# A change to a kernel

A Trainium2 kernel in raw Bass for eight cores. Each change is traced through the code before it is run; then its result is given, and at the end why.

## The inputs

From the reference program:

~~~python
kernel_name = 'mk_early_fusion_d1_tok_img256_r4_07d63d'
~~~

The reference program's inputs, by name, type and shape, before any split over the cores:

~~~text
x: float32 [8, 1, 1024, 64]
txt: float32 [8, 512, 64]
L0_tok_d_gamma_batched: float32 [1024, 1024]
L0_tok_Wq: float32 [64, 64]
L0_tok_bq: float32 [64]
L0_tok_Wk: float32 [64, 64]
L0_tok_bk: float32 [64]
L0_tok_Wv: float32 [64, 64]
L0_tok_bv: float32 [64]
L0_tok_Wo: float32 [64, 64]
L0_tok_bo: float32 [64]
L0_tok_prelu_a: float32 []
L0_attn_fw_norm: float32 [64]
L0_attn_fw_in_proj: float32 [256, 64]
L0_attn_fw_conv_w: float32 [128, 4]
L0_attn_fw_conv_b: float32 [128]
L0_attn_fw_x_proj: float32 [36, 128]
L0_attn_fw_dt_w: float32 [128, 4]
L0_attn_fw_dt_b: float32 [128]
L0_attn_fw_A_log: float32 [128, 16]
L0_attn_fw_D: float32 [128]
L0_attn_fw_out_proj: float32 [64, 128]
L0_attn_bw_norm: float32 [64]
L0_attn_bw_in_proj: float32 [256, 64]
L0_attn_bw_conv_w: float32 [128, 4]
L0_attn_bw_conv_b: float32 [128]
L0_attn_bw_x_proj: float32 [36, 128]
L0_attn_bw_dt_w: float32 [128, 4]
L0_attn_bw_dt_b: float32 [128]
L0_attn_bw_A_log: float32 [128, 16]
L0_attn_bw_D: float32 [128]
L0_attn_bw_out_proj: float32 [64, 128]
L0_ffn_attention_mask: float32 [8, 1, 1, 1024]
L0_ffn_wr: float32 [64, 1]
L0_ffn_br: float32 [1]
L0_ffn_w1: float32 [64, 256]
L0_ffn_b1: float32 [256]
L0_ffn_w2: float32 [256, 64]
L0_ffn_b2: float32 [64]
~~~

## The kernel

This version passes the check below. Parts that the changes do not touch are left out, as marked.

~~~python
from contextlib import ExitStack
import concourse.bass as bass
import concourse.mybir as mybir
from concourse.alu_op_type import AluOpType as ALU
F32 = mybir.dt.float32
BF16 = mybir.dt.bfloat16
ACT = mybir.ActivationFunctionType
AX_X = mybir.AxisListType.X
NCORES = 8
P = 128
DM = 64
TI, TX = 1024, 512
L = TI + TX
NT, NI = L // P, TI // P
DI = 128
NS = 16
RK = 4
CH = 512
NC = L // CH
TC = CH // P
HID = 4 * DM
KK = L // 2 - 1
EPS = 1e-5
TAPS = 4
UNITS = [(1, 2), (0, 0), (0, 1), (1, 1), (0, 2), (1, 0)]
NU = len(UNITS)
NORM_ORDER = [2, 0, 1]
FINAL_ORDER = [1, 2, 0]
HID_BANKS = [(0, 1), (2, 4), (0, 1)]
TPC, NSTRIP, PAIRS = 16, 4, 8
FIRST_ROWS = 96
PACK_FIRST = [("x_t", TI), ("w_qq", 2 * DM), ("w_kk", 2 * DM), ("w_v", DM)]
PACK_MIX = [("w_o2", DM), ("b_o", DM), ("slope", 1), ("ident", P)]
PACK_SSM = [("in_x", 2 * DI), ("conv_w", 2 * 2 * DI), ("norm", 2), ("in_z", 2 * DI), ("bc", 2 * 2 * NS),
            ("out_w", 2 * DM), ("a_log", 2 * TPC), ("conv_b", 2),
            ("dt_b", 2), ("skip_d", 2), ("fold", 32), ("gather", 4 * 32)]
PACK_DT = [("xp_dt", 2 * DI), ("dt_w", 2 * DI)]
PACK_FFN = [("w_1", HID), ("b_1", 2), ("w_2", 2 * P), ("b_2", 1), ("w_r", DM), ("b_r", 1), ("before", P), ("threshold", NT)]
PACKS = [("mix", PACK_MIX, P), ("ssm", PACK_SSM, P), ("dt", PACK_DT, RK), ("ffn", PACK_FFN, P)]
def width(pack):
    return sum(n for _, n in pack)
def at_least(eng, sem, value):
    if value > 0:
        eng.wait_ge(sem, value)
def build(nc, T, out):
    with ExitStack() as ctx:
        def sb(name, shape, dt=F32):
            return ctx.enter_context(nc.sbuf_tensor(name, shape, dt))
        def sem(name):
            return ctx.enter_context(nc.semaphore(name))
        psum = ctx.enter_context(nc.psum_tensor("psum", [P, 8, 512], F32))
        bank = [psum[:, i, :] for i in range(8)]
        W = {}
        packs = {}
        for pname, pack, _ in PACKS:
# ... lines 56 to 60 left out
        ident = W["ident"]
# ... lines 62 to 91 left out
        xc = sb("xc", [P, 2, L])
# ... lines 93 to 106 left out
        def carve(flat, *sizes):
            at = [sum(sizes[:i]) for i in range(len(sizes))]
            return [flat[:, o:o + n] for o, n in zip(at, sizes)]
        hid, y_t = carve(gamma[:, :, :, :].rearrange("p h s t -> p (h s t)"), 2 * L, L // 2)
        w_row = x_pair[:, 0:L]
        hid = hid.rearrange("p (g t) -> p g t", g=2)
        higher = states[:, 0:NT * L // 2].bitcast(BF16).rearrange("p (j t) -> p j t", j=NT)
        xl, sq3 = (b[:, :, :, :].rearrange("p c t d -> p (c t) d") for b in (x_mid, x_sq))
        x_sum, y_out = (b.rearrange("p (t d) -> p t d", t=NT) for b in
                        carve(x_rms[:, :, :, :, :].rearrange("p c t a d -> p (c t a d)"), *[NT * DM] * 2))
        stat3 = sb("stat3", [P, 12, NT])
        WT, Q, DOT = 4, 6, 8
        row_sum = sb("row_sum", [P, 3, NT])
# ... lines 120 to 122 left out
        dt_in, ffn_in = sem("dt_weights_in"), sem("ffn_weights_in")
# ... lines 124 to 147 left out
        dl_mm, du_mm = sem("delta_spread"), sem("du_spread")
        decay_done, drive_done = sem("decay_done"), sem("drive_done")
        u_in, u_driven = [[sem(f"{n}{i}") for i in range(2)] for n in ("u_spread", "pool_drive_done")]
        scanned, part_done, state_added = sem("scanned"), sem("c_product"), sem("state_added")
        skip_mm, gated, out_mm, added = sem("skip_multiplied"), sem("gated"), sem("out_multiplied"), sem("out_added")
        ones_row = sem("row_of_ones")
        n3 = sem("norm3_step")
        n3_log, n3_exp = sem("norm3_log"), sem("norm3_exp")
        x_summed = sem("x_summed")
        turned3, xt_copied = sem("turned3"), sem("xl_turned_copied")
        row_mm, row_copied = sem("weight_row_multiplied"), sem("weight_row_copied")
        hid_mm, hid_done = sem("hidden_multiplied"), sem("hidden_done")
        ffn_mm, y_t_done = sem("ffn_multiplied"), sem("ffn_out_copied")
        last_part = sem("last_c_product")
        compared, ranked = sem("compared"), sem("ranked")
        y_turned, final, out_ready, out_stored = sem("y_turned"), sem("final_step"), sem("out_ready"), sem("out_stored")
        block = ctx.enter_context(nc.Block())
        def tiles(c):
            return slice(TC * c, TC * (c + 1))
        def cols(c):
            return slice(CH * c, CH * (c + 1))
        def over(ap, n):
            t = ap.shape[1]
            return ap.rearrange("p (t o) -> p t o", o=1).to_broadcast([P, t, n])
        def pair(u, j):
            return PAIRS * u + j
        def pool_pairs(u):
            return (4, 7) if u < NU - 1 else (4,)
        def by_pool(J):
            return J % PAIRS in pool_pairs(J // PAIRS)
        def own(J):
            return sum(not by_pool(k) for k in range(J))
        def own_back(J, n):
            mine = [k for k in range(J) if not by_pool(k)]
            return mine[-n] if len(mine) >= n else None
        def unit_before(u):
            d, c = UNITS[u]
            before = c - 1 if d == 0 else c + 1
            return UNITS.index((d, before)) if 0 <= before < NC else None
        def chunk_ready(c):
            return NORM_ORDER.index(c) + 1
        def needs(d, c):
            other = c - 1 if d == 0 else c + 1
            return max(chunk_ready(x) for x in (c, other) if 0 <= x < NC)
        TURN_BANK = {2: 5, 0: 7, 1: 7}
        PIECES = [*((j, j, NT) for j in (TC, TC + 1)), *((j, TC, NT) for j in range(TC)),
                  *((j, j, NT) for j in range(TC + 2, NT)), *((j, j, TC) for j in range(TC))]
        ROW_BANK = [7, 7, 6]
        PRELU_OPS, LN_OPS, N3_OPS = 3, 14, 15
        DL_BANK, DU_BANK, Y_BANK, SIDE = 0, 4, bank[6], bank[7]
        LAST_OUT = bank[5]
        @block.sync
        def _(sp):
            sp.dma_start(front[0:FIRST_ROWS, 0:first_w], T["first"]).then_inc(x_in, 16)
            for i in range(8):
                hh, s = i // 4, 2 * (i % 4)
                sp.dma_start(gamma[:, hh, s:s + 2, :],
                             T["gamma_t"][s * P:(s + 2) * P, cols(hh)].rearrange("(s p) t -> p s t", p=P))\
                    .then_inc(gamma_in[i], 16)
            sp.dma_start(packs["ffn"][:, :], T["pack_ffn"]).then_inc(ffn_in, 16)
            def spread_u(u):
                for slot, j in enumerate(pool_pairs(u)):
                    sp.wait_ge(du_done, u + 1)
                    at_least(sp, scanned, 2 * pair(u - 1, j) + 2)
                    for i in range(2):
                        k = 2 * j + i
                        o = 32 * (k % NSTRIP) + 8 * (k // NSTRIP)
                        sp.dma_start(u_drive[:, slot, i, :],
                                     du[o:o + 8, u % 2, :].rearrange("p (o t) -> p o t", o=1).to_broadcast([8, NS, CH]))\
                            .then_inc(u_in[slot], 16)
            for u in range(NU):
                spread_u(u)
            for lo, up, ready, value in ((TC, NT, final, 8), (0, TC, out_ready, 1)):
                sp.wait_ge(ready, value)
                sp.dma_start(out[lo * P:up * P, :].rearrange("(t p) d -> p t d", p=P), y_out[:, lo:up, :])\
                    .then_inc(out_stored, 16)
            sp.wait_ge(out_stored, 32)
        @block.gpsimd
        def _(pool):
            g_ = nc.gpsimd
            g_.memset(x_pair[:, :], 0.0)
            g_.memset(zero_b[:, :], 0.0)
            g_.memset(ones_b[:, :], 1.0).then_inc(pool_fills, 1)
            g_.memset(zeros[:, :], 0.0).then_inc(zeros_set, 1)
            def finish_delta(u):
                pool.wait_ge(slog_done, u + 1)
                pool.wait_ge(relu_done, u + 1)
                g_.tensor_tensor(delta[:, u % 2, :], delta[:, u % 2, :], soft[:, :], ALU.add).then_inc(delta_done, 1)
            def delta_x(u):
                d, c = UNITS[u]
                pool.wait_ge(delta_done, u + 1)
                pool.wait_ge(silu_done, u + 1)
                at_least(pool, du_mm, 2 * own(pair(u - 1, 0)))
                for slot in range(2):
                    at_least(pool, u_in[slot], 32 * (u - 1))
                g_.tensor_tensor(du[:, u % 2, :], delta[:, u % 2, :], xc[:, d, cols(c)], ALU.mult).then_inc(du_done, 1)
            def c_product(u, j):
                J, (d, _) = pair(u, j), UNITS[u]
                pool.wait_ge(scanned, 2 * J + 2)
                pool.wait_ge(c_copied, u + 1)
                at_least(pool, state_added, 2 * (J - 3))
                if J == 0:
                    pool.wait_ge(ret_mm, 2 * NI)
                    pool.wait_ge(ln, LN_OPS * 2 + 7)
                if J == 1:
                    pool.wait_ge(ln, LN_OPS * 3)
                if u == NU - 2 and j == 6:
                    pool.wait_ge(n3, 8)
                if u == NU - 1 and j == 0:
                    pool.wait_ge(n3, N3_OPS)
                if u == NU - 1 and j == 4:
                    pool.wait_ge(n3, N3_OPS + 8)
                if u == NU - 1 and j == 5:
                    pool.wait_ge(n3, 2 * N3_OPS)
                g_.tensor_tensor(y_part[:, J % 4, :, :], h[d][:, 2 * j:2 * j + 2, :],
                                 c_all[:, u % 2, :].rearrange("p (o t) -> p o t", o=1).to_broadcast([P, 2, CH]),
                                 ALU.mult).then_inc(part_done, 1)
            def half_c_product(u, j):
                J, (d, _) = pair(u, j), UNITS[u]
                pool.wait_ge(scanned, 2 * J + 1)
                pool.wait_ge(state_added, 2 * (J - 3))
                g_.tensor_tensor(y_part[:, J % 4, 0, :], h[d][:, 2 * j, :], c_all[:, u % 2, :], ALU.mult).then_inc(part_done, 1)
            def drive_product(u, slot):
                pool.wait_ge(u_in[slot], 32 * (u + 1))
                pool.wait_ge(b_copied, u + 1)
                o = u_drive[:, slot, :, :]
                g_.tensor_tensor(o, o, b_all[:, u % 2, :].rearrange("p (o t) -> p o t", o=1).to_broadcast([P, 2, CH]),
                                 ALU.mult).then_inc(u_driven[slot], 1)
            finish_delta(0)
            delta_x(0)
            for u in range(NU):
                for j in range(PAIRS):
                    if pair(u, j) < NU * PAIRS - 1:
                        c_product(u, j)
                    else:
                        half_c_product(u, j)
                    if u == 0 and j == 0:
                        g_.memset(xl_t[:, :], 1.0).then_inc(ones_row, 1)
                    if j == 3 and u + 1 < NU:
                        finish_delta(u + 1)
                    if j == 4 and u + 1 < NU:
                        delta_x(u + 1)
                    if j == 1:
                        drive_product(u, 0)
                    if j == 4 and len(pool_pairs(u)) > 1:
                        drive_product(u, 1)
            for m, c in enumerate(FINAL_ORDER):
                pool.wait_ge(n3, N3_OPS * (m + 1))
                g_.tensor_tensor(x_sum[:, tiles(c), :], resid[:, tiles(c), :], xl[:, tiles(c), :], ALU.add).then_inc(x_summed, 1)
            pool.wait_ge(x_summed, NC)
            pool.wait_ge(final, 6)
            g_.tensor_tensor(y_out[:, 0:TC, :], y_out[:, 0:TC, :], x_sum[:, 0:TC, :], ALU.add).then_inc(out_ready, 1)
        @block.scalar
        def _(act):
            a = nc.scalar
            act.dma_start(resid[:, NI:NT, :], T["txt"].rearrange("(t p) d -> p t d", p=P)).then_inc(txt_in, 16)
            act.dma_start(packs["mix"][:, :], T["pack_mix"]).then_inc(mix_in, 16)
            act.dma_start(packs["dt"][0:RK, :], T["pack_dt"]).then_inc(dt_in, 16)
            act.dma_start(packs["ssm"][:, :], T["pack_ssm"]).then_inc(ssm_in, 16)
            nc.scalar.preload_act_table_set("natural_log_exp_and_others")
            def keys():
                act.wait_ge(k_mm, 1)
                a.activation(k_ext[:, cols(0)], bank[2][:, :], ACT.Copy).then_inc(k_copied, 1)
            def queries(i):
                act.wait_ge(q_mm, i + 1)
                a.activation(q_ext[:, cols(i)], bank[i][:, :], ACT.Copy).then_inc(q_copied, 1)
            def values():
                act.wait_ge(v_mm, 1)
                a.activation(v_all[:, :, :], bank[4][:, :].rearrange("p (s d) -> p s d", s=NI), ACT.Copy).then_inc(v_copied, 1)
            def retained(hh):
                act.wait_ge(ret_mm, NI * (hh + 1))
                a.activation(r_t[:, hh, :], bank[4 + hh][:, :], ACT.Copy).then_inc(ret_copied, 1)
            def root(c):
                n = chunk_ready(c) - 1
                act.wait_ge(ln, LN_OPS * n + 7)
                a.activation(stat[:, c, LOG:LOG + 2, :], stat[:, c, VE:VE + 2, :], ACT.Ln).then_inc(ln_log, 1)
                act.wait_ge(ln_log, n + 1)
                a.activation(stat[:, c, R0:R0 + 2, :], stat[:, c, LOG:LOG + 2, :], ACT.Exp, scale=-0.5).then_inc(ln_exp, 1)
            def normed(c):
                n = chunk_ready(c) - 1
                act.wait_ge(xn_turned, n + 1)
                a.activation(x_pair[0:DM, 3 + CH * c:3 + CH * (c + 1)], bank[TURN_BANK[c]][0:DM, :], ACT.Copy)
                a.activation(x_pair[DM:P, 2 + CH * c:2 + CH * (c + 1)], bank[TURN_BANK[c]][DM:P, :], ACT.Copy).then_inc(xn_copied, 1)
            def silu_x(u, source):
                d, c = UNITS[u]
                act.wait_ge(conv_mm, u + 1)
                a.activation(xc[:, d, cols(c)], source[:, :], ACT.Silu, bias=W["conv_b"][:, d:d + 1]).then_inc(silu_done, 1)
            def z_copy(u):
                d, c = UNITS[u]
                act.wait_ge(z_mm, u + 1)
                a.activation(sz[:, d, cols(c)], SIDE[:, :], ACT.Copy).then_inc(z_copied, 1)
            def session(u):
                d, c = UNITS[u]
                nc.scalar.preload_act_table_set("silu_and_others")
                silu_x(u, SIDE)
                act.wait_ge(z_copied, u)
                a.activation(sz[:, d, cols(c)], sz[:, d, cols(c)], ACT.Silu).then_inc(z_done, 1)
                nc.scalar.preload_act_table_set("natural_log_exp_and_others")
            def raw(u):
                d, _ = UNITS[u]
                act.wait_ge(raw_mm, u + 1)
                at_least(act, delta_done, u)
                a.activation(soft[:, :], SIDE[:, :], ACT.Abs, bias=W["dt_b"][:, d:d + 1]).then_inc(abs_done, 1)
                at_least(act, du_done, u - 1)
                at_least(act, dl_mm, 2 * pair(u - 1, 0))
                a.activation(delta[:, u % 2, :], SIDE[:, :], ACT.Relu, bias=W["dt_b"][:, d:d + 1]).then_inc(relu_done, 1)
            def softplus(u):
                act.wait_ge(abs_done, u + 1)
                a.activation(soft[:, :], soft[:, :], ACT.Exp, scale=-1.0).then_inc(sexp_done, 1)
                act.wait_ge(sexp_done, u + 1)
                a.activation(soft[:, :], soft[:, :], ACT.Ln, bias=1.0).then_inc(slog_done, 1)
            def b_copy(u):
                act.wait_ge(rep_mm, u + 1)
                at_least(act, drive_done, own(pair(u - 1, 0)))
                for slot in range(2):
                    at_least(act, u_driven[slot], u - 1)
                a.activation(b_all[:, u % 2, :], SIDE[:, :], ACT.Copy).then_inc(b_copied, 1)
            def c_copy(u):
                act.wait_ge(c_mm, u + 1)
                at_least(act, part_done, pair(u - 1, 0))
                a.activation(c_all[:, u % 2, :], SIDE[:, :], ACT.Copy).then_inc(c_copied, 1)
            def decays(J):
                u, j = divmod(J, PAIRS)
                d, _ = UNITS[u]
                for i in range(2):
                    act.wait_ge(dl_mm, 2 * J + i + 1)
                    o, n = bank[DL_BANK + 2 * (J % 2) + i], d * TPC + 2 * j + i
                    a.activation(o[:, :], o[:, :], ACT.Exp, scale=a_neg[:, n:n + 1]).then_inc(decay_done, 1)
# ... lines 376 to 383 left out
            a.activation(pick[:, :, :], W["fold"].rearrange("p (m o) -> p m o", o=1).to_broadcast([P, 32, NS]),
                         ACT.Copy).then_inc(pick_done, 1)
            for d in (1, 0):
                for k in range(2):
                    o = (2 * d + k) * NS
                    a.activation(bc_w[:, d, k, :].rearrange("p (o n) -> p o n", o=8),
                                 W["bc"][:, o:o + NS].rearrange("p (o n) -> p o n", o=1).to_broadcast([P, 8, NS]),
                                 ACT.Copy).then_inc(pick_done, 1)
            a.activation(a_neg[:, :], W["a_log"], ACT.Exp).then_inc(a_exp, 1)
            act.wait_ge(prep_mm, 1)
            a.activation(delta_w[:, :, :], SIDE[:, 0:2 * DI].rearrange("p (d c) -> p d c", d=2), ACT.Copy).then_inc(prep_a, 1)
            nc.scalar.preload_act_table_set("silu_and_others")
            silu_x(0, Y_BANK)
            d, c = UNITS[0]
            act.wait_ge(z_mm, 1)
            a.activation(sz[:, d, cols(c)], SIDE[:, :], ACT.Silu).then_inc(z_done, 1)
            raw(0)
            nc.scalar.preload_act_table_set("natural_log_exp_and_others")
# ... lines 402 to 409 left out
            decays(1)
            normed(0)
            z_copy(1)
            def root3(m):
                c = FINAL_ORDER[m]
                act.wait_ge(n3, N3_OPS * m + 6)
                a.activation(stat3[:, LOG, tiles(c)], stat3[:, VE, tiles(c)], ACT.Ln).then_inc(n3_log, 1)
                act.wait_ge(n3_log, m + 1)
                a.activation(stat3[:, R0, tiles(c)], stat3[:, LOG, tiles(c)], ACT.Exp, scale=-0.5).then_inc(n3_exp, 1)
            def turned(m):
                c = FINAL_ORDER[m]
                act.wait_ge(turned3, m + 1)
                act.wait_ge(ones_row, 1)
                for odd in range(2):
                    a.activation(xl_t[0:DM, cols(c)].rearrange("p (t o q) -> p t o q", o=2, q=P)[:, :, odd, :],
                                 SIDE[DM * odd:DM * (odd + 1), 0:2 * P].rearrange("p (t q) -> p t q", q=P),
                                 ACT.Copy).then_inc(xt_copied, 1)
            def weight_row(m):
                act.wait_ge(row_mm, m + 1)
                a.activation(w_row[:, cols(FINAL_ORDER[m])], bank[ROW_BANK[m]][:, :], ACT.Copy).then_inc(row_copied, 1)
            for u in range(NU):
                for j in range(PAIRS):
                    if u == NU - 2 and j == 7:
                        root3(0)
                    if u == NU - 1 and j == 5:
                        root3(1)
                    if u == 0 and j == 0:
                        root(1)
                    if pair(u, j) + 2 < NU * PAIRS:
                        decays(pair(u, j) + 2)
                    if u + 1 < NU:
# ... lines 441 to 461 left out
                        turned(1)
            def hidden(m):
                for hg in range(2):
                    act.wait_ge(hid_mm, 2 * m + hg + 1)
                    a.activation(hid[:, hg, cols(FINAL_ORDER[m])], bank[HID_BANKS[m][hg]][:, :], ACT.Gelu_apprx_tanh,
                                 bias=W["b_1"][:, hg:hg + 1]).then_inc(hid_done, 1)
            def ffn_out(m):
                c = FINAL_ORDER[m]
                act.wait_ge(ffn_mm, m + 1)
                for odd in range(2):
                    rows = slice(DM * odd, DM * (odd + 1))
                    last = a.activation(y_t[rows, c * 256:(c + 1) * 256].rearrange("p (t q) -> p t q", q=P),
                                        bank[HID_BANKS[m][0]][rows, :].rearrange("p (t o q) -> p t o q", o=2, q=P)[:, :, odd, :],
                                        ACT.Identity, bias=W["b_2"][rows, 0:1])
                last.then_inc(y_t_done, 1)
            root3(2)
            nc.scalar.preload_act_table_set("gelu_apprx_tanh_and_others")
            hidden(0)
            weight_row(2)
            turned(2)
            hidden(1)
            ffn_out(0)
            hidden(2)
            ffn_out(1)
            ffn_out(2)
        @block.tensor
        def _(pe):
            t_ = nc.tensor
            def mm(o, lhsT, rhs, start=True, stop=True, **kw):
                return t_.matmul(o, lhsT, rhs, start=start, stop=stop, **kw)
            def score(p):
                hh, s = divmod(2 * p, NI)
                pe.wait_ge(gamma_in[p], 16)
                at_least(pe, sc_mixed, p - 1)
                for i in range(2):
                    rows = slice(DM * i, DM * i + DM)
                    mm(bank[2 * (p % 2) + i][:, :], k_ext[rows, (s + i) * P:(s + i + 1) * P], q_ext[rows, cols(hh)])\
                        .then_inc(sc_mm, 1)
            def retain(p):
                hh, s = divmod(2 * p, NI)
                pe.wait_ge(sc_mixed, p + 1)
                for i in range(2):
                    mm(bank[4 + hh][DM * i:DM * i + DM, :], v_all[:, s + i, :], mixed[:, 2 * (p % 2) + i, :],
                       start=s == 0, stop=s == NI - 2).then_inc(ret_mm, 1)
            def mixer_out(hh):
                pe.wait_ge(ret_copied, hh + 1)
                pe.wait_ge(silu_done, 1)
                o = 256 * hh
                for i in range(TC):
                    last = mm(Y_BANK[:, o + i * DM:o + (i + 1) * DM], r_t[:, hh, i * P:(i + 1) * P], W["w_o2"])
                last.then_inc(y_mm, 1)
            def turn(c):
                n = chunk_ready(c) - 1
                pe.wait_ge(ln, LN_OPS * n + 12)
                if TURN_BANK[c] == 7:
                    pe.wait_ge(c_copied, c + 1)
                for q in range(TC):
                    last = t_.transpose(bank[TURN_BANK[c]][:, q * P:(q + 1) * P], x_rms[:, c, q, :, :].rearrange("p a d -> p (a d)"), ident)
                last.then_inc(xn_turned, 1)
            def conv_z(u):
                d, c = UNITS[u]
                at = CH * c + (2 if d == 0 else 3)
                pe.wait_ge(xn_copied, needs(d, c))
                if u == 0:
                    pe.wait_ge(prep_a, 1)
                at_least(pe, added, u - 2)
                mm(SIDE[:, :], gate_w[:, d, :], x_pair[:, at:at + CH]).then_inc(z_mm, 1)
            def conv_x(u, target):
                d, c = UNITS[u]
                o = CH * c + (0 if d == 0 else 3)
                at_least(pe, z_copied, u)
                mm(target[:, :], tap_w[:, d, 0, :], x_pair[:, o:o + CH], stop=False)
                mm(target[:, :], tap_w[:, d, 1, :], x_pair[:, o + 2:o + 2 + CH], start=False).then_inc(conv_mm, 1)
            def raw_delta(u):
                d, c = UNITS[u]
                pe.wait_ge(silu_done, u + 1)
                if u == 0:
                    pe.wait_ge(z_done, 1)
                mm(SIDE[:, :], delta_w[:, d, :], xc[:, d, cols(c)]).then_inc(raw_mm, 1)
            def b_rows(u):
                d, c = UNITS[u]
                pe.wait_ge(relu_done, u + 1)
                mm(SIDE[:, :], bc_w[:, d, 0, :], xc[:, d, cols(c)]).then_inc(rep_mm, 1)
            def c_rows(u):
                d, c = UNITS[u]
                pe.wait_ge(b_copied, u + 1)
                mm(SIDE[:, :], bc_w[:, d, 1, :], xc[:, d, cols(c)]).then_inc(c_mm, 1)
            def project(u):
                d, _ = UNITS[u]
                pe.wait_ge(gated, u + 1)
                if u < NU - 1:
                    pe.wait_ge(c_copied, min(u + 3, NU))
                    if u == NU - 2:
                        pe.wait_ge(row_copied, 1)
                    o = SIDE
                else:
                    pe.wait_ge(drive_done, own(NU * PAIRS))
                    o = LAST_OUT
                for i in range(TC):
                    last = mm(o[:, i * DM:(i + 1) * DM], y_gate[:, i * P:(i + 1) * P], W["out_w"][:, d * DM:(d + 1) * DM])
                last.then_inc(out_mm, 1)
            def strip(J, i):
                return (2 * J + i) % NSTRIP
            def spread(o, J, i, data):
                k = 2 * (J % PAIRS) + i
                rows = slice(32 * strip(J, i), 32 * strip(J, i) + 32)
                kk = k // NSTRIP
                return mm(o[:, :], pick[rows, 8 * kk:8 * kk + 8, :].rearrange("p m n -> p (m n)"), data[rows, :])
            def spread_delta(J, i):
                u = J // PAIRS
                pe.wait_ge(delta_done, u + 1)
                at_least(pe, scanned, 2 * (J - 2) + i + 1)
                if J < 2:
                    pe.wait_ge(sc_mixed, NI - 1 + J)
                spread(bank[DL_BANK + 2 * (J % 2) + i], J, i, delta[:, u % 2, :]).then_inc(dl_mm, 1)
            def keep_clock(J):
                pe.wait_ge(scanned, 2 * (J - 2) + 1)
                pe.wait_ge(zeros_set, 1)
                mm(bank[DL_BANK + 2 * (J % 2)][:, :], zeros[:, 0:P], zeros[:, :])
            def fill(u, j):
                middle = {1: 1, 4: 1, 6: 1}
                light = {0: {0: 3, 1: 2, 4: 1, 6: 1}, 1: middle, 2: middle, 3: middle, 4: {**middle, 7: 2},
                         5: {0: 2, 1: 2, 2: 1, 3: 1, 5: 3, 6: 2, 7: 1}}
                return light[u].get(j, 0)
            def spread_du(J, i):
                u = J // PAIRS
                pe.wait_ge(du_done, u + 1)
                at_least(pe, drive_done, own(J))
                if J == 0:
                    pe.wait_ge(ret_copied, 2)
                spread(bank[DU_BANK + i], J, i, du[:, u % 2, :]).then_inc(du_mm, 1)
            def skip(u):
                d, c = UNITS[u]
                at_least(pe, gated, u)
                if u == 0:
                    pe.wait_ge(prelu, PRELU_OPS + 1)
                pe.wait_ge(prep_v, 7)
                mm(Y_BANK[:, :], diag_w[:, d, :], xc[:, d, cols(c)], skip_group_check=True).then_inc(skip_mm, 1)
            def add_state(J, i):
                u, j = divmod(J, PAIRS)
                kk, s = (2 * j + i) // NSTRIP, strip(J, i)
                pe.wait_ge(part_done, J + 1)
                if J == NU * PAIRS - 1 and i == 1:
                    pe.wait_ge(last_part, 1)
                mm(Y_BANK[32 * s:32 * s + 32, :], W["gather"][:, 32 * kk:32 * kk + 32], y_part[:, J % 4, i, :],
                   start=False, stop=kk == 3, skip_group_check=True).then_inc(state_added, 1)
            def prepare_delta():
                pe.wait_ge(dt_in, 16)
                for d in range(2):
                    last = mm(SIDE[:, d * DI:(d + 1) * DI], W["xp_dt"][0:RK, d * DI:(d + 1) * DI],
                              W["dt_w"][0:RK, d * DI:(d + 1) * DI])
                last.then_inc(prep_mm, 1)
            pe.wait_ge(fills, 1)
            for _ in range(3):
# ... lines 616 to 621 left out
            for s in range(NI):
                last = mm(bank[4][:, s * DM:(s + 1) * DM], x_t[:, s * P:(s + 1) * P], W["w_v"])
            last.then_inc(v_mm, 1)
            pe.wait_ge(mix_in, 16)
            turn(2)
# ... lines 627 to 658 left out
                spread_delta(0, i)
                spread_du(0, i)
            mixer_out(1)
            for i in range(2):
                spread_delta(1, i)
                spread_du(1, i)
            turn(0)
            pe.wait_ge(prep_v, 7)
            conv_z(1)
            for i in range(2):
                spread_du(2, i)
            conv_x(1, SIDE)
            def turn3(m):
                c = FINAL_ORDER[m]
                pe.wait_ge(n3, N3_OPS * (m + 1))
                pe.wait_ge(added, (NU - 2, NU - 1, NU - 1)[m])
                at_least(pe, row_copied, min(m, 1) + (m == 1))
                at_least(pe, xt_copied, 2 * m)
                for q in range(2):
                    t = TC * c + 2 * q
                    last = t_.transpose(SIDE[:, q * P:(q + 1) * P], xl[:, t:t + 2, :].rearrange("p t d -> p (t d)"), ident)
                last.then_inc(turned3, 1)
            def weight_rows(m):
                pe.wait_ge(n3, N3_OPS * m + 14)
                if m == 0:
                    pe.wait_ge(xt_copied, 2)
                if m == 1:
                    pe.wait_ge(added, NU - 1)
                if m == 2:
                    pe.wait_ge(gated, NU)
                for q in range(TC):
                    t = TC * FINAL_ORDER[m] + q
                    last = mm(bank[ROW_BANK[m]][:, q * P:(q + 1) * P], stat3[:, WT, t:t + 1].to_broadcast([P, P]), ident)
                last.then_inc(row_mm, 1)
            END = NU * PAIRS
            for J in range(END):
# ... lines 695 to 741 left out
            def hidden(m):
                pe.wait_ge(ffn_in, 16)
                pe.wait_ge(ones_row, 1)
                pe.wait_ge(xt_copied, 2 * m + 2)
                pe.wait_ge(scanned, 2 * END)
                at_least(pe, y_t_done, m - 1)
                for hg in range(2):
                    mm(bank[HID_BANKS[m][hg]][:, :], W["w_1"][:, hg * P:(hg + 1) * P], xl_t[:, cols(FINAL_ORDER[m])])\
                        .then_inc(hid_mm, 1)
            def ffn_out(m):
                c = FINAL_ORDER[m]
                pe.wait_ge(hid_done, 2 * m + 2)
                for hg in range(2):
                    last = mm(bank[HID_BANKS[m][0]][:, :], W["w_2"][:, hg * P:(hg + 1) * P], hid[:, hg, cols(c)],
                              start=hg == 0, stop=hg == 1)
                last.then_inc(ffn_mm, 1)
            def turn_out(m):
                pe.wait_ge(y_t_done, m + 1)
                pe.wait_ge(added, NU)
                pe.wait_ge(hid_done, 4)
                for t in range(TC * FINAL_ORDER[m], TC * (FINAL_ORDER[m] + 1), 2):
                    last = t_.transpose(bank[4 + t // 8][:, t % 8 * DM:(t % 8 + 2) * DM], y_t[:, t * DM:(t + 2) * DM], ident)
                last.then_inc(y_turned, 1)
            def ranks(k):
                j, lo, up = PIECES[k]
                pe.wait_ge(compared, k + 1)
                for t in range(lo, up):
                    last = mm(bank[3][:, t:t + 1], higher[:, j, t * P:(t + 1) * P], ones_b[:, 0:1],
                              start=False, stop=k == len(PIECES) - 1, skip_group_check=True)
                last.then_inc(ranked, 1)
            project(NU - 1)
            hidden(0)
            hidden(1)
            pe.wait_ge(pool_fills, 1)
            mm(bank[3][:, 0:NT], ones_b[:, :], zero_b[:, :], stop=False, skip_group_check=True)
            ranks(0)
            ranks(1)
            weight_rows(2)
            turn3(2)
            ffn_out(0)
            ffn_out(1)
            hidden(2)
            for k in range(2, 2 + TC):
                ranks(k)
            turn_out(0)
            ffn_out(2)
            turn_out(1)
            for k in range(2 + TC, len(PIECES) - TC):
                ranks(k)
            turn_out(2)
            for k in range(len(PIECES) - TC, len(PIECES)):
                ranks(k)
        @block.vector
        def _(dve):
            v = nc.vector
            v.memset(y_gate[:, :], 0.0).then_inc(fills, 1)
            v.memset(front[FIRST_ROWS:P, 0:first_w], 0.0).then_inc(fills, 1)
            v.memset(row_sum[:, :, :], 0.0)
            def keys():
                dve.wait_ge(k_mm, 2)
                dve.wait_ge(k_copied, 1)
                v.tensor_copy(k_ext[:, cols(1)], bank[3][:, :]).then_inc(k_copied, 1)
            def mix(p):
                hh, s = divmod(2 * p, NI)
                dve.wait_ge(sc_mm, 2 * p + 2)
                dve.wait_ge(gamma_in[p], 16)
                at_least(dve, ret_mm, 2 * (p - 1))
                at = slice(2 * (p % 2), 2 * (p % 2) + 2)
                v.tensor_tensor(mixed[:, at, :], gamma[:, hh, s:s + 2, :], psum[:, at, :], ALU.mult).then_inc(sc_mixed, 1)
            def prelus(hh):
                n = PRELU_OPS * hh
                dve.wait_ge(y_mm, hh + 1)
                y = Y_BANK[:, 256 * hh:256 * hh + 256].rearrange("p (t d) -> p t d", t=TC)
                bias = W["b_o"].rearrange("p (o d) -> p o d", o=1).to_broadcast([P, TC, DM])
                at_least(dve, prelu, n)
                v.tensor_tensor(y_bias[:, :, :], y, bias, ALU.add).then_inc(prelu, 1)
                dve.wait_ge(prelu, n + 1)
                v.tensor_scalar(y_neg[:, :, :], y_bias[:, :, :], 0.0, W["slope"][:, 0:1], ALU.min, ALU.mult).then_inc(prelu, 1)
                dve.wait_ge(prelu, n + 2)
                v.scalar_tensor_tensor(resid[:, tiles(hh), :], y_bias[:, :, :], 0.0, y_neg[:, :, :], ALU.max, ALU.add)\
                    .then_inc(prelu, 1)
            def newton(st, r, x):
                return [
                    lambda: v.tensor_tensor(st(NW), st(R0), st(R0), ALU.mult),
                    lambda: v.tensor_tensor(st(NW), st(NW), st(x), ALU.mult),
                    lambda: v.tensor_scalar(st(NW), st(NW), -0.5, 1.5, ALU.mult, ALU.add),
                    lambda: v.tensor_tensor(st(r), st(NW), st(R0), ALU.mult),
                ]
# ... lines 830 to 832 left out
                def st(k):
                    return stat[:, c, k, :]
                def both(k):
                    return stat[:, c, k:k + 2, :]
# ... lines 837 to 862 left out
            def products(J):
                u = J // PAIRS
                dve.wait_ge(b_copied, u + 1)
                dve.wait_ge(du_mm, 2 * own(J) + 2)
                if own_back(J, 3) is not None:
                    dve.wait_ge(scanned, 2 * own_back(J, 3) + 2)
                v.tensor_tensor(drive[:, own(J) % 3, :, :], psum[:, DU_BANK:DU_BANK + 2, :],
                                b_all[:, u % 2, :].rearrange("p (o t) -> p o t", o=1).to_broadcast([P, 2, CH]),
                                ALU.mult).then_inc(drive_done, 1)
            def scans(J):
                u, j = divmod(J, PAIRS)
# ... lines 874 to 876 left out
                for i in range(2):
                    o = h[d][:, 2 * j + i, :]
                    if before is not None:
                        dve.wait_ge(scanned, 2 * pair(before, j) + i + 1)
                        dve.wait_ge(part_done, pair(before, j) + 1)
                    if by_pool(J):
                        slot = pool_pairs(u).index(j)
                        dve.wait_ge(u_driven[slot], u + 1)
                        driven = u_drive[:, slot, i, way]
                    else:
                        dve.wait_ge(drive_done, own(J) + 1)
                        driven = drive[:, own(J) % 3, i, way]
                    dve.wait_ge(decay_done, 2 * J + i + 1)
                    v.tensor_tensor_scan(o[:, way], bank[DL_BANK + 2 * (J % 2) + i][:, way], driven,
                                         0.0 if before is None else o[:, end:end + 1], ALU.mult, ALU.add).then_inc(scanned, 1)
            def gate(u):
                d, c = UNITS[u]
                dve.wait_ge(state_added, TPC * (u + 1))
                dve.wait_ge(skip_mm, u + 1)
                dve.wait_ge(z_done, u + 1)
                at_least(dve, out_mm, u)
                v.tensor_tensor(y_gate[:, :], Y_BANK[:, :], sz[:, d, cols(c)], ALU.mult).then_inc(gated, 1)
            def add_out(u):
                _, c = UNITS[u]
                dve.wait_ge(out_mm, u + 1)
                at_least(dve, added, u)
                x, o = resid[:, tiles(c), :], SIDE if u < NU - 1 else LAST_OUT
                v.tensor_tensor(x, x, o[:, 0:TC * DM].rearrange("p (t d) -> p t d", t=TC), ALU.add).then_inc(added, 1)
            def steps_of(norm_steps, n):
                for _ in range(n):
                    next(norm_steps)
            def taps(d):
                v.scalar_tensor_tensor(
                    tap_w[:, d, :, :],
                    W["in_x"][:, d * DI:(d + 1) * DI].rearrange("p (o c) -> p o c", o=1).to_broadcast([P, 2, DI]),
                    W["norm"][:, d:d + 1],
                    W["conv_w"][:, d * 2 * DI:(d + 1) * 2 * DI].rearrange("p (o c) -> p o c", o=2), ALU.mult, ALU.mult)\
                    .then_inc(prep_v, 1)
                v.tensor_scalar(gate_w[:, d, :], W["in_z"][:, d * DI:(d + 1) * DI], W["norm"][:, d:d + 1], None,
                                ALU.mult).then_inc(prep_v, 1)
# ... lines 917 to 924 left out
            dve.wait_ge(a_exp, 1)
            v.tensor_scalar(a_neg[:, :], a_neg[:, :], -1.0, None, ALU.mult).then_inc(prep_v, 1)
            taps(0)
            mix(2)
            for d in range(2):
                v.tensor_scalar(diag_w[:, d, :], ident, W["skip_d"][:, d:d + 1], None, ALU.mult).then_inc(prep_v, 1)
            mix(3)
            mix(4)
# ... lines 933 to 941 left out
            def norm3(m, steps):
                c = FINAL_ORDER[m]
                x, y, sq = resid[:, tiles(c), :], xl[:, tiles(c), :], sq3[:, tiles(c), :]
                def st(k):
                    return stat3[:, k, tiles(c)]
# ... lines 947 to 958 left out
                    lambda: v.tensor_tensor(y, y, over(st(RSTD), DM), ALU.mult),
                ]
                assert len(todo) == N3_OPS
                for i in steps:
                    at_least(dve, n3, N3_OPS * m + i)
                    if i == 0:
                        dve.wait_ge(added, max(k + 1 for k in range(NU) if UNITS[k][1] == c))
                    if i == 6:
                        dve.wait_ge(ffn_in, 16)
                    if i == 8:
                        dve.wait_ge(n3_exp, m + 1)
                    todo[i]().then_inc(n3, 1)
            def compare(k):
                j, lo, up = PIECES[k]
                dve.wait_ge(n3, N3_OPS * FINAL_ORDER.index(j // TC) + 14)
                dve.wait_ge(row_copied, 2 if up == NT else 3)
                w, hi = stat3[:, WT, j:j + 1], higher[:, j, :]
                if lo == j:
                    last = v.scalar_tensor_tensor(hi[:, j * P:(j + 1) * P], w_row[:, j * P:(j + 1) * P], w, W["before"],
                                                  ALU.is_le, ALU.mult, accum_out=row_sum[:, 0, j:j + 1])
                at = slice(max(lo, j + 1) * P, up * P)
                if at.start < at.stop:
                    slot = 1 if up == NT else 2
                    last = v.tensor_scalar(hi[:, at], w_row[:, at], w, 0.0, ALU.is_le, ALU.add,
                                           accum_out=row_sum[:, slot, j:j + 1])
                last.then_inc(compared, 1)
            def last_c_product():
                J = NU * PAIRS - 1
                u, j = divmod(J, PAIRS)
                d, _ = UNITS[u]
                dve.wait_ge(scanned, 2 * J + 2)
                dve.wait_ge(c_copied, u + 1)
                dve.wait_ge(state_added, 2 * (J - 3))
                v.tensor_tensor(y_part[:, J % 4, 1, :], h[d][:, 2 * j + 1, :], c_all[:, u % 2, :], ALU.mult).then_inc(last_part, 1)
            BEFORE_ROOT, AFTER_ROOT = range(8), range(8, N3_OPS)
            END = NU * PAIRS
# ... lines 995 to 1015 left out
                    norm3(1, BEFORE_ROOT)
                if u == NU - 1 and j == 5:
                    norm3(1, AFTER_ROOT)
            last_c_product()
            compare(0)
            gate(NU - 1)
            compare(1)
            add_out(NU - 1)
            norm3(2, BEFORE_ROOT)
            norm3(2, AFTER_ROOT)
            for k in range(2, len(PIECES)):
                compare(k)
            def st3(k):
                return stat3[:, k, :]
            dve.wait_ge(compared, len(PIECES))
            q = st3(Q)
            v.tensor_tensor(q, row_sum[:, 0, :], W["threshold"], ALU.add).then_inc(final, 1)
            for i in (1, 2):
                dve.wait_ge(final, i)
                v.tensor_tensor(q, q, row_sum[:, i, :], ALU.add).then_inc(final, 1)
            dve.wait_ge(final, 3)
            dve.wait_ge(ranked, len(PIECES))
            v.tensor_tensor(q, bank[3][:, 0:NT], q, ALU.is_lt).then_inc(final, 1)
            dve.wait_ge(final, 4)
            v.tensor_tensor(q, q, st3(WT), ALU.mult).then_inc(final, 1)
            dve.wait_ge(final, 5)
            dve.wait_ge(y_turned, NC)
            for k, (lo, up) in enumerate(((0, 8), (8, NT))):
                v.tensor_tensor(y_out[:, lo:up, :], bank[4 + k][:, 0:(up - lo) * DM].rearrange("p (t d) -> p t d", d=DM),
                                over(q[:, lo:up], DM), ALU.mult).then_inc(final, 1)
            dve.wait_ge(final, 7)
            dve.wait_ge(x_summed, NC)
            v.tensor_tensor(y_out[:, TC:NT, :], y_out[:, TC:NT, :], x_sum[:, TC:NT, :], ALU.add).then_inc(final, 1)
def pack(layout, arrays, rows):
    import numpy as np
    parts = []
    for name, n in layout:
        a = np.asarray(arrays[name], np.float32).reshape(-1, n)
        parts.append(np.concatenate([a, np.zeros((rows - a.shape[0], n), np.float32)]))
    return np.ascontiguousarray(np.concatenate(parts, axis=1))
def layouts(I):
    import numpy as np
    def tok(n):
        return np.asarray(I[f"L0_tok_{n}"])
    def ffn(n):
        return np.asarray(I[f"L0_ffn_{n}"])
    def both(n):
        return [np.asarray(I[f"L0_attn_{d}_{n}"]) for d in ("fw", "bw")]
    def side(arrays):
        return np.concatenate(arrays, axis=1)
    def down(*arrays):
        return np.concatenate(arrays, axis=0)
    def col(a):
        return a.reshape(-1, 1)
    eye = np.eye(P, dtype=np.float32)
    rows = np.arange(P)
    A = {}
    def first(x):
        return pack(PACK_FIRST, {**A, "x_t": down(x.T, np.ones((1, TI), np.float32))}, FIRST_ROWS)
# ... lines 1075 to 1104 left out
def kernel(**inputs):
# ... lines 1106 to 1113 left out
    T = {n: nc.dram_tensor(f"in_{n}", a.shape, F32, kind="ExternalInput").ap() for n, a in maps[0].items()}
    out = nc.dram_tensor("out", (L, DM), F32, kind="ExternalOutput").ap()
# ... lines 1116 to 1120 left out
~~~

## The check

Each version is built for the chip and then run in the instruction-level simulator with its race detector on. The run must end, and the outputs must be finite and agree with the reference within bounds. A version can fail by a data race, a semaphore race, a deadlock, NaN or inf, wrong values, a read of memory that it has not written, or a refusal by the build. The simulator fills memory that was never written with NaN and refuses most reads of bytes that still belong to an earlier tile.

## Change 1, to the kernel above

~~~diff
--- before.py
+++ after.py
@@ -160,6 +160,7 @@
         ffn_mm, y_t_done = sem("ffn_multiplied"), sem("ffn_out_copied")
         last_part = sem("last_c_product")
         compared, ranked = sem("compared"), sem("ranked")
+        pool_compared, rows_summed, mask_copied = sem("pool_compared"), sem("rows_summed"), sem("mask_copied")
         y_turned, final, out_ready, out_stored = sem("y_turned"), sem("final_step"), sem("out_ready"), sem("out_stored")
         block = ctx.enter_context(nc.Block())
         def tiles(c):
@@ -190,12 +191,14 @@
             other = c - 1 if d == 0 else c + 1
             return max(chunk_ready(x) for x in (c, other) if 0 <= x < NC)
         TURN_BANK = {2: 5, 0: 7, 1: 7}
-        PIECES = [*((j, j, NT) for j in (TC, TC + 1)), *((j, TC, NT) for j in range(TC)),
-                  *((j, j, NT) for j in range(TC + 2, NT)), *((j, j, TC) for j in range(TC))]
+        PIECES = [*((j, j, NT) for j in (TC, TC + 1)), *((j, TC, NT) for j in (0, 1)),
+                  *((j, j, j + 1) for j in range(TC + 2, NT)), *((j, j, TC) for j in range(TC))]
+        POOL_PIECES = [*((j, j + 1, NT) for j in range(TC + 2, NT - 1)), *((j, TC, NT) for j in (2, 3))]
         ROW_BANK = [7, 7, 6]
         PRELU_OPS, LN_OPS, N3_OPS = 3, 14, 15
         DL_BANK, DU_BANK, Y_BANK, SIDE = 0, 4, bank[6], bank[7]
         LAST_OUT = bank[5]
+        MASK = bank[5][:, 256:256 + P]
         @block.sync
         def _(sp):
             sp.dma_start(front[0:FIRST_ROWS, 0:first_w], T["first"]).then_inc(x_in, 16)
@@ -291,9 +294,26 @@
                         drive_product(u, 0)
                     if j == 4 and len(pool_pairs(u)) > 1:
                         drive_product(u, 1)
-            for m, c in enumerate(FINAL_ORDER):
+            def pool_compare(k):
+                j, lo, up = POOL_PIECES[k]
+                pool.wait_ge(scanned, 2 * NU * PAIRS)
+                pool.wait_ge(last_part, 1)
+                pool.wait_ge(state_added, TPC * NU)
+                pool.wait_ge(n3, N3_OPS * FINAL_ORDER.index(j // TC) + 14)
+                pool.wait_ge(row_copied, 2)
+                g_.tensor_scalar(higher[:, j, lo * P:up * P], w_row[:, lo * P:up * P], stat3[:, WT, j:j + 1], None,
+                                 ALU.is_le).then_inc(pool_compared, 1)
+            def add_inputs(m):
+                c = FINAL_ORDER[m]
                 pool.wait_ge(n3, N3_OPS * (m + 1))
                 g_.tensor_tensor(x_sum[:, tiles(c), :], resid[:, tiles(c), :], xl[:, tiles(c), :], ALU.add).then_inc(x_summed, 1)
+            for k in range(3):
+                pool_compare(k)
+            pool.wait_ge(n3, N3_OPS * NC)
+            for k in range(3, len(POOL_PIECES)):
+                pool_compare(k)
+            for m in range(NC):
+                add_inputs(m)
             pool.wait_ge(x_summed, NC)
             pool.wait_ge(final, 6)
             g_.tensor_tensor(y_out[:, 0:TC, :], y_out[:, 0:TC, :], x_sum[:, 0:TC, :], ALU.add).then_inc(out_ready, 1)
@@ -474,16 +494,31 @@
                                         bank[HID_BANKS[m][0]][rows, :].rearrange("p (t o q) -> p t o q", o=2, q=P)[:, :, odd, :],
                                         ACT.Identity, bias=W["b_2"][rows, 0:1])
                 last.then_inc(y_t_done, 1)
+            def sum_rows(k):
+                j, lo, up = POOL_PIECES[k]
+                act.wait_ge(pool_compared, k + 1)
+                act.wait_ge(gated, NU)
+                a.activation(xc[:, 0, 0:(up - lo) * P], higher[:, j, lo * P:up * P], ACT.Copy,
+                             accum_out=row_sum[:, 1, j:j + 1]).then_inc(rows_summed, 1)
+            act.wait_ge(drive_done, own(NU * PAIRS))
+            act.wait_ge(ffn_in, 16)
+            a.activation(MASK, W["before"], ACT.Copy).then_inc(mask_copied, 1)
             root3(2)
             nc.scalar.preload_act_table_set("gelu_apprx_tanh_and_others")
             hidden(0)
             weight_row(2)
             turned(2)
+            for k in range(3):
+                sum_rows(k)
             hidden(1)
             ffn_out(0)
+            sum_rows(3)
             hidden(2)
             ffn_out(1)
+            sum_rows(4)
             ffn_out(2)
+            sum_rows(5)
+            sum_rows(6)
         @block.tensor
         def _(pe):
             t_ = nc.tensor
@@ -762,13 +797,17 @@
                 for t in range(TC * FINAL_ORDER[m], TC * (FINAL_ORDER[m] + 1), 2):
                     last = t_.transpose(bank[4 + t // 8][:, t % 8 * DM:(t % 8 + 2) * DM], y_t[:, t * DM:(t + 2) * DM], ident)
                 last.then_inc(y_turned, 1)
-            def ranks(k):
-                j, lo, up = PIECES[k]
-                pe.wait_ge(compared, k + 1)
+            def count(j, lo, up, stop=False):
                 for t in range(lo, up):
                     last = mm(bank[3][:, t:t + 1], higher[:, j, t * P:(t + 1) * P], ones_b[:, 0:1],
-                              start=False, stop=k == len(PIECES) - 1, skip_group_check=True)
+                              start=False, stop=stop, skip_group_check=True)
                 last.then_inc(ranked, 1)
+            def ranks(k):
+                pe.wait_ge(compared, k + 1)
+                count(*PIECES[k], stop=k == len(PIECES) - 1)
+            def pool_ranks(k):
+                pe.wait_ge(pool_compared, k + 1)
+                count(*POOL_PIECES[k])
             project(NU - 1)
             hidden(0)
             hidden(1)
@@ -778,17 +817,23 @@
             ranks(1)
             weight_rows(2)
             turn3(2)
+            for k in range(3):
+                pool_ranks(k)
             ffn_out(0)
             ffn_out(1)
             hidden(2)
-            for k in range(2, 2 + TC):
+            for k in range(2, 4):
                 ranks(k)
             turn_out(0)
+            pool_ranks(3)
+            pool_ranks(4)
             ffn_out(2)
             turn_out(1)
-            for k in range(2 + TC, len(PIECES) - TC):
+            for k in range(4, len(PIECES) - TC):
                 ranks(k)
+            pool_ranks(5)
             turn_out(2)
+            pool_ranks(6)
             for k in range(len(PIECES) - TC, len(PIECES)):
                 ranks(k)
         @block.vector
@@ -971,10 +1016,11 @@
             def compare(k):
                 j, lo, up = PIECES[k]
                 dve.wait_ge(n3, N3_OPS * FINAL_ORDER.index(j // TC) + 14)
-                dve.wait_ge(row_copied, 2 if up == NT else 3)
+                dve.wait_ge(row_copied, 2 if lo >= TC else 3)
+                dve.wait_ge(mask_copied, 1)
                 w, hi = stat3[:, WT, j:j + 1], higher[:, j, :]
                 if lo == j:
-                    last = v.scalar_tensor_tensor(hi[:, j * P:(j + 1) * P], w_row[:, j * P:(j + 1) * P], w, W["before"],
+                    last = v.scalar_tensor_tensor(hi[:, j * P:(j + 1) * P], w_row[:, j * P:(j + 1) * P], w, MASK,
                                                   ALU.is_le, ALU.mult, accum_out=row_sum[:, 0, j:j + 1])
                 at = slice(max(lo, j + 1) * P, up * P)
                 if at.start < at.stop:
@@ -1028,13 +1074,14 @@
             def st3(k):
                 return stat3[:, k, :]
             dve.wait_ge(compared, len(PIECES))
+            dve.wait_ge(rows_summed, len(POOL_PIECES))
             q = st3(Q)
             v.tensor_tensor(q, row_sum[:, 0, :], W["threshold"], ALU.add).then_inc(final, 1)
             for i in (1, 2):
                 dve.wait_ge(final, i)
                 v.tensor_tensor(q, q, row_sum[:, i, :], ALU.add).then_inc(final, 1)
             dve.wait_ge(final, 3)
-            dve.wait_ge(ranked, len(PIECES))
+            dve.wait_ge(ranked, len(PIECES) + len(POOL_PIECES))
             v.tensor_tensor(q, bank[3][:, 0:NT], q, ALU.is_lt).then_inc(final, 1)
             dve.wait_ge(final, 4)
             v.tensor_tensor(q, q, st3(WT), ALU.mult).then_inc(final, 1)
~~~

### Trace

1. The hunks, in order.
 - Semaphores `pool_compared`, `rows_summed` and `mask_copied` are added.
 - `PIECES` is redrawn, `POOL_PIECES` is new, and `MASK` names columns 256 to 383 of PSUM bank 5.
 - Pool gets `pool_compare` (writes `higher`, reads `w_row` and `stat3`), and `add_inputs` moves behind it.
 - Scalar gets `sum_rows` (reads `higher`, writes `xc[:, 0, ...]` and `row_sum[:, 1, j]`) and the copy of `W["before"]` into `MASK`.
 - Tensor gets `count` and `pool_ranks`, with a new tail order on bank 3.
 - Vector's `compare` waits on `mask_copied`, reads `MASK`, and has a new `row_copied` condition.
 - The final step waits for `rows_summed` and a larger `ranked`.

2. Piece coverage. With TC = 4 and NT = 12, `PIECES` is (4,4,12), (5,5,12), (0,4,12), (1,4,12), then (6,6,7) to (11,11,12), then (0,0,4) to (3,3,4): 2 + 2 + 6 + 4 = 14. `POOL_PIECES` is (6,7,12), (7,8,12), (8,9,12), (9,10,12), (10,11,12), (2,4,12), (3,4,12): 7. Row 6 has its diagonal on Vector and 7..11 on Pool. Row 11 has only its diagonal. Rows 2 and 3 have 4..11 on Pool and j..3 on Vector. Every block on or above the diagonal appears once, so the counts cover the old set.

3. `row_sum` slots. Vector writes slot 1 for j = 4, 5, 0, 1. For (6,6,7), `at` is 896 to 896, so slot 1 is skipped. Scalar writes slot 1 for j = 6..10, 2, 3. For up = 4 Vector uses slot 2. No element has two writers after the memset, and `act.wait_ge(gated, NU)` places that Vector memset before the Scalar writes.

4. Is the weight row there in time? Pool pieces start at column block 4 or later, which are chunks 1 and 2. `FINAL_ORDER = [1, 2, 0]` makes `row_copied` 2 exactly those. Vector's `2 if lo >= TC else 3` gives 2 for (6,6,7) and 3 for (0,0,4), whose columns are chunk 0. `n3` is 14 for j = 6 and 7, 29 for j = 8..10, and 44 for j = 2 and 3; each is step 14 of the right chunk.

5. Does Pool overwrite live states through `higher`? `scanned` at 96, `last_part` at 1 and `state_added` at 96 are awaited. The last requires all of Pool's `part_done` and Tensor's reads of the products. Scans and state reads are over.

6. Is `xc` free as Scalar's scratch? `gated` at 6 follows `skip_mm` at 6, the last Tensor read of `xc`. Pool's reads in `delta_x` precede `du_done`, which the scans and gate depend on. The longest write is 8 * 128 = 1024 columns, inside L = 1536. Successive `sum_rows` overwrite that scratch from one engine, whose queue the Trainium skill's PSUM page calls strict FIFO. Nothing reads the scratch.

7. Operand legality. Pool's `tensor_scalar` has only SBUF operands. Scalar's copy to `MASK` writes fp32, as the PSUM write rule wants. Vector's `scalar_tensor_tensor` has one tensor in PSUM (`MASK`), one in SBUF and an SBUF pointer scalar, within the one-PSUM-input rule. Scalar's accumulator output is an ordinary feature of ACTIVATE.

8. Can the tails deadlock? Scalar's mask copy needs `drive_done` and `ffn_in`; Vector's `compare(0)` needs that copy; `gate(5)` follows. `root3(2)` needs `n3` 36, after `add_out(5)`. Tensor runs `weight_rows(2)` and `turn3(2)` before `pool_ranks(0..2)`, so Scalar's `weight_row(2)` and `turned(2)` pass before its sums. Pool's fourth compare needs `n3` 45, from Vector. `sum_rows(3)` comes after Scalar's `ffn_out(0)`, whose matmuls need only `hid_done` and earlier Pool compares. `ranked` ends at 14 + 7 = 21, as awaited. No cycle appears.

9. Is the mask copy ordered against bank 5's earlier users? `act.wait_ge(drive_done, own(NU * PAIRS))` lets Vector's last `products` read of banks 4 and 5 finish, and that read followed the `spread_du` writes. Against the later writer, `project(5)` waits `gated` at 6, and `gate(NU - 1)` stands after `compare(0)`, which waited for `mask_copied`. The copy is ordered on both sides, and so is the read in `compare(0)`.

10. The next reader of `MASK` is `compare(1)`, piece (5,5,12). Since `lo == j`, it executes `scalar_tensor_tensor(..., w, MASK, ...)`, reading bank 5 columns 256 to 383 on all partitions. The Vector order is `compare(0)`, `gate(NU - 1)`, `compare(1)`, `add_out(NU - 1)`. Completion of `gate(5)` raises `gated` to 6, which releases `project(5)`: `pe.wait_ge(gated, u + 1)`, then `drive_done`, then four matmuls into `LAST_OUT`, bank 5 columns 0 to 255, on all partitions.

11. Does anything hold `project(5)` until `compare(1)` has read? The waits in its last-unit branch are `gated` and `drive_done` only. `ranks(1)` waits on `compared` 2 but stands later in Tensor's order. Nothing holds `compare(1)` until `out_mm` 6 either; that wait is in `add_out`, behind it. Both become runnable at the end of the same gate. The columns differ, so no byte is lost to an overwrite, and the start flag clears bits rather than the mask's data. The bank and all four quadrants are the same.

12. Is disjointness of columns enough? The Trainium skill's PSUM page says a TensorE write and a VectorE access in the same bank and quadrant at once collide even at disjoint columns, and that guarding must be by bank. The old code read `W["before"]` from SBUF here and had no such pair.

13. Does it occur again? `turn_out(1)` handles t = 8 and 10 and writes bank `4 + t // 8` = 5, columns 0 to 255. It waits for `y_t_done` 2, `added` 6 and `hid_done` 4; `ranks(2)` and `ranks(3)` before it give `compared` 4. Vector's `compare(4)` to `compare(13)` all have `lo == j` and read `MASK` from bank 5. `ranks(4)` and later come after `turn_out(1)`, so those reads are unordered with the transposes too.

14. Bank 3 accumulation: the opening matmul on `[:, 0:NT]` precedes every `count` with `start=False`, and the `stop` flag falls on the last piece of `PIECES`, issued last. This place is sound.

15. Weighing. Counts, aliases, waits and row sums close. Parts of `norm3` and the Vector loop are left out, but the pair in steps 10 and 11 is wholly printed. The forecast is a PSUM bank conflict in bank 5, first between `compare(1)` on Vector and `project(5)` on Tensor, with `turn_out(1)` against later diagonal compares as the second place. What keeps a pass possible is that the bytes are disjoint, should the detector look only at addresses or the accesses miss each other in time.

Verdict before the run: it fails with a data race (chance of passing: 30 in 100).

### Result

The version failed with a data race.

~~~text
PsumBankConflict: PSUM bank conflict (core 0): PE WRITE(psum) and the earlier DVE READ(psum) both use PSUM bank 5, partitions 0-31, and nothing orders them: the earlier instruction is DVE instruction #245 and engine PE is only synchronized with DVE instructions through #244.
Prior Instruction I-2946 : DVE TensorScalarPtr wait:S[mask_copied]>=1 out=[dt.bfloat16@states_set+8320:[[22528, 128], [1, 128]], dt.float32@row_sum_set+5:[[36, 128], [1, 1]]] in=[dt.float32@x_pair_set+640:[[1544, 128], [1, 128]], dt.float32@stat3_set+53:[[144, 128], [1, 1]], dt.float32@psum_set+2816:[[4096, 128], [1, 128]]] op0=AluOpType.is_le reverse0=False op1=AluOpType.mult reverse1=False apply_transpose=False is_tensor_scalar_addr=False is_scalar_tensor_tensor=True is_tensor_tensor_scan=False negate_second_output=False 
Current Instruction I-1955 :  PE Matmult wait:S[drive_done]>=37 out=[dt.float32@psum_set+2560:[[4096, 128], [1, 64]]] in=[dt.float32@ssm_weights_set+1154:[[1416, 128], [1, 64]], dt.float32@y_gate_set:[[512, 128], [1, 128]]] start_tensor_calc=True stop_tensor_calc=True tile_size=(128, 128) tile_position=(0, 0) 
~~~

## Trying a fix

Steps 10 to 12 found it: DVE #245, `compare(1)`, reads `MASK` (2816 = 5 * 512 + 256); PE writes 2560, `LAST_OUT`, knowing DVE only through #244, the gate. Step 13's `turn_out(1)` repeats it. Bank 5 must belong to `MASK`; bank 6 is free for both writers.

~~~diff
--- before.py
+++ after.py
@@ -198,5 +198,5 @@
         PRELU_OPS, LN_OPS, N3_OPS = 3, 14, 15
         DL_BANK, DU_BANK, Y_BANK, SIDE = 0, 4, bank[6], bank[7]
-        LAST_OUT = bank[5]
+        LAST_OUT = bank[6]
         MASK = bank[5][:, 256:256 + P]
         @block.sync
@@ -796,5 +796,5 @@
                 pe.wait_ge(hid_done, 4)
                 for t in range(TC * FINAL_ORDER[m], TC * (FINAL_ORDER[m] + 1), 2):
-                    last = t_.transpose(bank[4 + t // 8][:, t % 8 * DM:(t % 8 + 2) * DM], y_t[:, t * DM:(t + 2) * DM], ident)
+                    last = t_.transpose(bank[4 + 2 * (t // 8)][:, t % 8 * DM:(t % 8 + 2) * DM], y_t[:, t * DM:(t + 2) * DM], ident)
                 last.then_inc(y_turned, 1)
             def count(j, lo, up, stop=False):
@@ -1089,5 +1089,5 @@
             dve.wait_ge(y_turned, NC)
             for k, (lo, up) in enumerate(((0, 8), (8, NT))):
-                v.tensor_tensor(y_out[:, lo:up, :], bank[4 + k][:, 0:(up - lo) * DM].rearrange("p (t d) -> p t d", d=DM),
+                v.tensor_tensor(y_out[:, lo:up, :], bank[4 + 2 * k][:, 0:(up - lo) * DM].rearrange("p (t d) -> p t d", d=DM),
                                 over(q[:, lo:up], DM), ALU.mult).then_inc(final, 1)
             dve.wait_ge(final, 7)
~~~

In bank 6, `project(5)` waits for `gated` 6, the last `Y_BANK` read. `weight_rows(2)` waits for `n3` 44, which follows `add_out(5)`. `turn_out(1)` waits for `y_t_done` 2, behind `weight_row(2)` on Scalar. Vector's final read follows `y_turned` 3. No wait is added, so no deadlock is added. The risks are a left-out use of bank 6 and a second fault of the change that the conflict hid; a pass is likely. Chance of passing: 85 in 100.

The patched version failed with a data race.

~~~text
RaceCondition: Single-core race (core 0)
WRITE(xc) without proper synchronization with prior op WRITE(xc) which is Activation instruction #197, but this WRITE is only synchronized with Activation instructions through #191.
Prior Instruction I-867 : ACT Activation wait:S[gated]>=6 out=[dt.float32@xc_set:[[3072, 128], [1, 640]], dt.float32@row_sum_set+18:[[36, 128], [1, 1]]] in=[dt.bfloat16@states_set+10112:[[22528, 128], [1, 640]], 0, 1, 0] func=ActivationFunctionType.Copy  update:S[rows_summed]++1
Current Instruction I-870 : ACT Activation wait:S[gated]>=6 out=[dt.float32@xc_set:[[3072, 128], [1, 512]], dt.float32@row_sum_set+19:[[36, 128], [1, 1]]] in=[dt.bfloat16@states_set+11776:[[22528, 128], [1, 512]], 0, 1, 0] func=ActivationFunctionType.Copy  update:S[rows_summed]++1
~~~

### A second try, on top of the first

The first try's fault is gone; a second, which it hid, now shows. Both instructions are Scalar's `sum_rows`: `row_sum` offset 18 is slot 1, j = 6, with 5 * 128 = 640 columns; offset 19 is j = 7, with 512. Both write `xc[:, 0, 0:...]`. The prior one is #197, but the current one is synchronized with Scalar only through #191, because its waits, `pool_compared` and `gated`, count nothing from #197. Step 6 took queue order to be enough for the scratch; the detector wants completion. The change's `a.activation(xc[:, 0, ...` line without such a wait set it off. Each sum must wait for `rows_summed` to reach k, the count of all earlier sums. Put inside `sum_rows`, one wait covers all seven calls and keeps the scratch.

~~~diff
--- before.py
+++ after.py
@@ -498,4 +498,5 @@
                 j, lo, up = POOL_PIECES[k]
                 act.wait_ge(pool_compared, k + 1)
+                at_least(act, rows_summed, k)
                 act.wait_ge(gated, NU)
                 a.activation(xc[:, 0, 0:(up - lo) * P], higher[:, j, lo * P:up * P], ACT.Copy,
~~~

The calls run in order k = 0 to 6 and each adds one, so `rows_summed` at k means that every earlier scratch write has completed. The wait depends only on earlier Scalar instructions, so it closes no cycle, and the final count stays 7. The risk is what this race hid: the later `turn_out(1)` in bank 6 and the Pool pieces had not yet been confirmed. Their printed waits hold, which makes a pass likely. Chance of passing: 86 in 100.

The patched version passed the check.

The patched version passes, and nothing reported bank 5, bank 6 or the scratch; it was not run on a chip. It cures both faults: the two Tensor writers leave `MASK`'s bank, and each `sum_rows` waits for the earlier ones. Nothing printed reads the scratch, so the wait in `sum_rows` changes no result there; it gives the order that the detector asks for. The change's aims stay. No run tested the `turn_out(1)` move alone. The move to bank 6 was argued from the printed uses of that bank; parts of the Tensor, Scalar and Vector loops are left out, and for those only the passing run speaks.

## Why change 1 failed

Two rules decide the case. By the message and the Trainium skill's PSUM page, two engines must be kept apart by bank and quadrant; disjoint columns do not help. Before the change, the diagonal compares read `W["before"]` from SBUF, so they touched no PSUM bank. Vector's own printed reads of bank 5, in `products`, `add_out` and the final step, are ordered against `project(NU - 1)` and `turn_out(1)` by `drive_done`, `out_mm`, `added` and `y_turned`. By that page a chip is harmed when the two overlap: status 1004 and wrong read data (not run).

The second rule comes from the second run: two overlapping SBUF writes by Scalar need a wait from which the completion of the first follows, directly or through another engine, or an explicit drain between them. Queue order does not satisfy the detector, even where nothing reads the bytes. Before the change, Scalar had no `sum_rows`, and its printed writes of `xc`, in `silu_x`, go to one slice `xc[:, d, cols(c)]` per unit, so they do not overlap each other.

The trace in hindsight. The forecast was right about the first fault. Steps 10 to 12 decided it, naming the very pair of the message. Step 8 is false in "whose matmuls need only `hid_done` and earlier Pool compares": in Tensor's order they also stand behind `ranks(1)` (`compared` 2), `weight_rows(2)` (`n3` 44) and `turn3(2)` (`n3` 45). No cycle follows from that, and the patched version ran to its end. The first result settles step 15's doubt whether the detector looks only at addresses. Step 13's second pair, `turn_out(1)` against later diagonal compares, follows from the printed code but was not reported; the patched version lacks it, since that writer left bank 5. Step 6 saw the overlapping scratch writes and let queue order stand for completion; the second run refused that, so step 15's "waits ... close" was too wide. Step 8 also rests partly on the left-out Vector loop.

To carry over. When an operand is moved into unused columns of a PSUM bank, list every other engine's access to that whole bank in the same quadrants and find the wait that orders each against the new reads, not only against the fill. When Scalar reuses an SBUF scratch, find the wait or the explicit drain that implies the completion of its previous write, even if nothing reads it; a wait may count that write itself or something ordered after its completion.
